# A change to a kernel

A Trainium2 kernel in raw Bass. Each change is traced through the code before it is run; then its result is given, and at the end why.

## The inputs

From the reference program:

~~~python
kernel_name = 'mk_gnn_preln_d4_gnn_r8_953ea3'
~~~

The reference program's inputs, by name, type and shape:

~~~text
x: float32 [12500, 16]
src: int32 [400000]
dst: int32 [400000]
edge_attr_8: float32 [400000, 8]
node_vec1: float32 [12500, 1]
L0_gnn_W1: float32 [16, 96]
L0_gnn_a_src1: float32 [3, 32]
L0_gnn_a_dst1: float32 [3, 32]
L0_gnn_b1: float32 [96]
L0_gnn_W2: float32 [96, 32]
L0_gnn_a_src2: float32 [1, 32]
L0_gnn_a_dst2: float32 [1, 32]
L0_gnn_b2: float32 [32]
L0_gnn_Wf: float32 [32, 16]
L0_gnn_bf: float32 [16]
L1_gnn_W1: float32 [64, 32]
L1_gnn_b1: float32 [64]
L1_gnn_W2: float32 [16, 64]
L1_gnn_b2: float32 [16]
L2_gnn_W_msg_tp: float32 [16, 8, 16]
L2_gnn_W_msg_lin: float32 [16, 16]
L2_gnn_W_upd_tp: float32 [16, 16, 16]
L2_gnn_W_upd_lin: float32 [16, 16]
L3_gnn_pre_w1: float32 [16, 256]
L3_gnn_pre_b1: float32 [256]
L3_gnn_pre_w2: float32 [256, 256]
L3_gnn_pre_b2: float32 [256]
L3_gnn_conv_w: float32 [256, 256]
L3_gnn_conv_b: float32 [256]
L3_gnn_post_w1: float32 [512, 256]
L3_gnn_post_b1: float32 [256]
L3_gnn_post_w2: float32 [256, 16]
L3_gnn_post_b2: float32 [16]
~~~

## The kernel

This version passes the check below. Parts that the changes do not touch are left out, as marked.

~~~python
from contextlib import ExitStack
import concourse.bass as bass
from concourse import mybir
F32 = mybir.dt.float32
I32 = mybir.dt.int32
BF16 = mybir.dt.bfloat16
ALU = mybir.AluOpType
ACT = mybir.ActivationFunctionType
AX = mybir.AxisListType
ds = bass.ds
P = 128
N = 12500
# ... lines 13 to 19 left out
SUB = 25
# ... lines 21 to 23 left out
HID = 256
SETS = 2
PER_SET = 5
assert EP * P == E and NCH * CH == EP
def bcast(ap, shape):
    return ap.to_broadcast(shape)
class Chain:
    def __init__(self, eng, sem, base=0):
        self.eng, self.sem, self.base, self.n = eng, sem, base, 0
    def __call__(self, ins):
        ins.then_inc(self.sem, 1)
        self.n += 1
        self.eng.wait_ge(self.sem, self.base + self.n)
def chunks(eng, count, peel, body, ring=2, tail=0):
    assert (count - peel - tail) % ring == 0
    for k in range(peel):
        body(k, k % ring)
    with eng.Fori(0, (count - peel - tail) // ring) as i:
        for j in range(ring):
            body(i * ring + (peel + j), (peel + j) % ring)
    for k in range(count - tail, count):
        body(k, k % ring)
def held(eng, *values):
    return [v if isinstance(v, int) else eng.snap(v) for v in values]
def first(k, n):
    return isinstance(k, int) and k < n
class Kernel:
# ... lines 51 to 57 left out
    def ps(self, name, shape, ctx):
        self.uid += 1
        return ctx.enter_context(self.nc.psum_tensor(f"{name}_{self.uid}", shape, F32))
    def sem(self, name, ctx):
        self.uid += 1
        s = ctx.enter_context(self.nc.semaphore(f"{name}_{self.uid}"))
        if s.num in self.sem_seen:
            self.sem_old.append(s)
        self.sem_seen.add(s.num)
        return s
# ... lines 68 to 78 left out
    def setup(self):
# ... lines 80 to 83 left out
        self.same = sb("same", [P, EP])
# ... lines 85 to 97 left out
        self.tail = sb("last_rows", [P, HID])
# ... lines 99 to 102 left out
        with ExitStack() as c:
# ... lines 104 to 112 left out
            pq = self.ps("bc", [P, 512], c)
            NB = EP // SUB
            samp = sb("samp", [P, NB], F32, c)
            samples = self.dram("samples", (P, NB))
            with self.block() as block:
# ... lines 118 to 146 left out
                def _(g):
                    g.memset(self.ident[:], 0.0).then_inc(s_pool, 1)
                    g.memset(self.lower[:], 1.0).then_inc(s_pool, 1)
                    g.iota(ioi[:], pattern=[[1, NT + 1]], base=0, channel_multiplier=NT).then_inc(s_pool, 1)
                    g.iota(pi[:], pattern=[[0, 1]], base=0, channel_multiplier=1).then_inc(s_pool, 1)
                    g.wait_ge(s_pool, 4)
                    g.affine_select(out=self.ident[:], in_=self.ident[:], compare_op=ALU.not_equal, fill=1.0,
                                    base=0, pattern=[[-1, P]], channel_multiplier=1).then_inc(s_pool, 1)
                    g.affine_select(out=self.lower[:], in_=self.lower[:], compare_op=ALU.is_gt, fill=0.0,
                                    base=0, pattern=[[-1, P]], channel_multiplier=1).then_inc(s_pool, 1)
                @block.vector
                def _(v):
# ... lines 159 to 163 left out
                    v.tensor_copy(samp[:], dstf[:, 0:EP:SUB]).then_inc(s_dve, 1)
                    v.tensor_copy(self.srcf[:], self.sidx[:])
                    v.tensor_copy(self.dst0_i[:], dsti[:, 0:1])
                    v.memset(self.same[:, 0:1], 0.0)
                    v.tensor_tensor(self.same[:, 1:EP], dstf[:, 1:EP], dstf[:, 0:EP - 1], ALU.is_equal)
# ... lines 169 to 187 left out
            g3 = sb("g3", [P, NT + 1, SUB], I32, c)
            tmp = sb("tmp", [P, NT], F32, c)
            pos = sb("pos", [P, NT], F32, c)
            s_v, s_i, s_g2u = (self.sem(x, c) for x in ("dve_chain", "indices", "samples_used"))
            s_g2, s_g3 = self.dsem("samples_in"), self.dsem("edges_in")
            with self.block() as block:
                @block.vector
                def _(v):
# ... lines 196 to 214 left out
                    for s in range(3):
# ... lines 216 to 219 left out
                        v.sem_inc(s_g2u, 1)
# ... lines 221 to 224 left out
                    g3f = cmp_[:].rearrange("p a b -> p (a b)")[:, 0:(NT + 1) * SUB].rearrange("p (a b) -> p a b", b=SUB)
                    w(v.tensor_tensor(g3f, g3[:], bcast(io[:].unsqueeze(2), [P, NT + 1, SUB]), ALU.is_lt))
                    w(v.tensor_reduce(rp[:], g3f, AX.X, ALU.add))
                    w(v.scalar_tensor_tensor(rp[:], blk_[:], float(SUB), rp[:], ALU.mult, ALU.add))
# ... lines 229 to 238 left out
                def _(g):
# ... lines 240 to 248 left out
                    rows = t["dst"].rearrange("(r c) -> r c", c=SUB)
# ... lines 250 to 252 left out
    def layer_norm(self):
        nc = self.nc
        with ExitStack() as c:
# ... lines 256 to 260 left out
            s_v, s_var, s_std = (self.sem(x, c) for x in ("dve_chain", "variance", "std"))
# ... lines 262 to 284 left out
    def linear(self, X, K, W, M, Y, bias=None, add=False):
# ... lines 286 to 288 left out
        assert groups * GT == NT
        with ExitStack() as c:
            pt = [self.ps(f"xT_ps{b}", [P, 2, 512], c) for b in range(2)]
            py = [self.ps(f"y_ps{b}", [P, 512], c) for b in range(2)]
# ... lines 293 to 295 left out
            s_t, s_c, s_y, s_o = (self.sem(x, c) for x in ("transposed", "copied", "product", "stored"))
            at = lambda b, i: pt[b][0:K, i // 4, (i % 4) * P:(i % 4 + 1) * P]
            loop = dict(peel=2, tail=2 - groups % 2)
            with self.block() as block:
                @block.gpsimd
                def _(pool):
                    def stage(g, b):
                        if not first(g, 2):
                            pool.wait_ge(s_t, g - 1)
                        pool.tensor_copy(xs[b][:], X[:, ds(g * GT, GT), 0:K]).then_inc(s_s, 1)
                    chunks(pool, groups, body=stage, **loop)
                @block.tensor
                def _(pe):
                    def turn(g, b):
                        pe.wait_ge(s_s, g + 1)
                        pe.sem_inc(s_p, 1)
                        if not first(g, 2):
                            pe.wait_ge(s_c, g - 1)
                            pe.sem_inc(s_p, 1)
                        for i in range(GT):
                            last = pe.transpose(at(b, i), xs[b][:, i, :], self.ident[:])
                        last.then_inc(s_t, 1)
                    def product(g, b):
                        if not (isinstance(g, int) and g == groups - 1):
                            turn(g + 1, 1 - b)
# ... lines 321 to 326 left out
                    turn(0, 0)
                    chunks(pe, groups, body=product, **loop)
                @block.scalar
                def _(a):
                    def copy(g, b):
# ... lines 332 to 335 left out
                        last = nc.scalar.activation(xT[b][0:K, 0:n4 * P], pt[b][0:K, 0, 0:n4 * P], ACT.Copy)
                        if GT > 4:
                            last = nc.scalar.activation(xT[b][0:K, 4 * P:GT * P], pt[b][0:K, 1, 0:(GT - 4) * P], ACT.Copy)
                        last.then_inc(s_c, 1)
                    chunks(a, groups, body=copy, **loop)
                @block.vector
                def _(v):
                    def store(g, b):
                        y = Y[:, ds(g * GT, GT), 0:M]
# ... lines 345 to 352 left out
                    chunks(v, groups, body=store, **loop)
# ... lines 354 to 371 left out
    def fixup(self, rows, W, tail, heads=0):
# ... lines 373 to 375 left out
        with ExitStack() as c:
            sb, ps, sem = (lambda n, s, d=F32: self.sb(n, s, d, c)), (lambda n, s: self.ps(n, s, c)), (lambda n: self.sem(n, c))
# ... lines 378 to 380 left out
            S = sb("sums", [P, 1 + P])
# ... lines 382 to 387 left out
            A = ps("transposed", [P, 4, P])
            B = ps("back", [P, 4, P])
            s_v, s_pe, s_vp, s_act, s_va = (sem(x) for x in (
                "dve_chain", "pe_done", "dve_for_pe", "exp_done", "dve_for_act"))
# ... lines 392 to 394 left out
            with self.block() as block:
# ... lines 396 to 408 left out
                def _(pe):
                    for n, (a, m) in enumerate(pieces):
                        pe.wait_ge(s_vp, 2 * n + 1)
                        last = pe.transpose(A[0:m, 0, :], tail[:, a:a + m], self.ident[:])
# ... lines 413 to 416 left out
                        last = pe.transpose(B[:, 0, 0:m], S[0:m, 1:1 + P], self.ident[0:m, 0:m])
# ... lines 418 to 430 left out
                def _(v):
# ... lines 432 to 435 left out
                    if heads:
# ... lines 437 to 439 left out
                        w(v.tensor_copy(heads_of(mx[:]), bcast(tail[:, W:R].unsqueeze(2), [P, heads, F])))
                    v.memset(M[:, 0:1], -BIG)
                    v.memset(S[:, 0:1], 0.0).then_inc(s_vp, 1)
                    for n, (a, m) in enumerate(pieces):
                        v.wait_ge(s_pe, 2 * n + 1)
                        if heads:
# ... lines 446 to 451 left out
                            w(v.tensor_tensor_scan(S[0:m, 1:1 + P], T[0:m, :], U[0:m, :], 0.0, ALU.mult, ALU.add))
                            w(v.tensor_tensor(T[0:m, :], M[0:m, 0:P], nc_[0:m, :], ALU.add))
                            w(v.tensor_scalar(M[0:m, 1:1 + P], T[0:m, :], -BIG, None, ALU.max))
                        else:
                            w(v.tensor_tensor_scan(S[0:m, 1:1 + P], self.flag[0:m, :], A[0:m, 0, :], 0.0, ALU.mult, ALU.add))
                        w(v.tensor_tensor(T[0:m, :], S[0:m, 0:P], self.cont[0:m, :], ALU.mult))
                        v.tensor_copy(S[0:m, 1:1 + P], T[0:m, :]).then_inc(s_vp, 1)
# ... lines 459 to 484 left out
    def gat_edges(self, tab, WT, heads, F, starts, rows, ad_col, histogram):
        nc = self.nc
        W = heads * (F + 1)
        R = W + heads
        with ExitStack() as c:
# ... lines 490 to 492 left out
            G = [sb(f"gathered{b}", [P, CH, WT]) for b in range(2)]
# ... lines 494 to 504 left out
            s_used, s_v, s_e, s_x, s_done, s_pass = (sem(x) for x in (
                "inputs_used", "dve_chain", "exponents_ready", "exp_done", "rows_ready", "pool_passed"))
# ... lines 507 to 510 left out
            if histogram:
# ... lines 512 to 519 left out
                hp = self.ps("histogram", [P, 512], c)
                s_io, s_oh, s_ohu = (sem(x) for x in ("iota", "onehots_ready", "onehots_used"))
                assert NT * P >= N and NT <= P
            with self.block() as block:
                @block.sync
                def _(sp):
                    def load(k, b):
                        at, used = held(sp, k * CH, k - 1)
                        if not first(k, 2):
                            sp.wait_ge(s_used, used)
                        sp.dma_start(IX[b][:], srcv[:, ds(at, CH)]).then_inc(s_ix[b], 16)
                        sp.dma_start(ST[b][:], stv[:, ds(at, CH), :]).then_inc(s_st[b], 16)
                    chunks(sp, NCH, 3, load)
                @block.gpsimd
                def _(g):
                    if histogram:
                        g.iota(ioi[:], pattern=[[1, P]], base=0, channel_multiplier=0).then_inc(s_io, 1)
                    g.indirect_dma_start(D0[:], None, tab, bass.IndirectOffsetOnAxis(ap=self.dst0_i[:], axis=0)).then_inc(s_d0, 16)
                    def gather(k, b):
                        g.wait_ge(s_ix[b], (k - b) * 8 + 16)
                        g.sem_inc(s_pass, 1)
                        for j in range(CH):
                            g.indirect_dma_start(G[b][:, j, :], None, tab, bass.IndirectOffsetOnAxis(
                                ap=IX[b][:, j:j + 1], axis=0)).then_inc(s_g[b], 16)
                    chunks(g, NCH, 3, gather)
                @block.vector
                def _(v):
                    w0 = Chain(v, s_v)
                    v.tensor_scalar(neg[:], self.same[:], 1.0, BIG, ALU.subtract, ALU.mult)
# ... lines 549 to 554 left out
                    K = [0]
# ... lines 556 to 570 left out
                    def compute(k, b):
                        w = Chain(v, s_v, w0.n + k * K[0] if not first(k, 1) else w0.n)
                        sm, ng = self.same[:, ds(k * CH, CH)], neg[:, ds(k * CH, CH)]
# ... lines 574 to 584 left out
                        w(v.tensor_tensor(AD_E(b), AD[b][:], G[b][:, :, 0:heads].rearrange("p c h -> p h c"), ALU.add))
# ... lines 586 to 599 left out
                        for h in range(heads):
                            w(v.tensor_tensor(PR[:], G[b][:, :, heads:heads + F].rearrange("p c f -> p f c"),
# ... lines 602 to 607 left out
                        v.tensor_copy(OUT[b][:, :, W:R], M[b][:, :, 1:1 + CH].rearrange("p h c -> p c h")).then_inc(s_done, 1)
                        v.sem_inc(s_used, 1)
                        if first(k, 1):
                            K[0] = w.n
                        assert w.n == K[0]
                    EE = sb("scores", [P, heads, CH])
                    AD_E = lambda b: EE[:]
                    chunks(v, NCH, 3, compute)
                    v.wait_ge(s_done, NCH)
                    v.tensor_copy(self.tail[:, 0:R], OUT[(NCH - 1) % 2][:, CH - 1, :])
                @block.scalar
                def _(a):
                    def exps(k, b):
                        at = k * CH if isinstance(k, int) else a.snap(k * CH)
                        a.wait_ge(s_e, k + 1)
                        nc.scalar.activation(X[:], X[:], ACT.Exp).then_inc(s_x, 1)
                        a.wait_ge(s_done, k + 1)
                        a.dma_start(outv[:, ds(at, CH), :], OUT[b][:]).then_inc(s_o[b], 16)
                    chunks(a, NCH, 3, exps)
                    for b in range(2):
                        a.wait_ge(s_o[b], 16 * ((NCH + 1 - b) // 2))
                if histogram:
                    @block.tensor
                    def _(pe):
                        def count(k, b):
# ... lines 633 to 641 left out
                        chunks(pe, NCH, 3, count)
# ... lines 643 to 664 left out
        self.fixup(rows, W, self.tail, heads)
    def gat_nodes(self, TN, heads, F, ad_col, rows, S):
        nc = self.nc
        W = heads * (F + 1)
        with ExitStack() as c:
# ... lines 670 to 675 left out
            s_v, s_a, s_x = (self.sem(n, c) for n in ("dve_chain", "exponents_ready", "exp_done"))
            with self.block() as block:
                @block.vector
                def _(v):
# ... lines 680 to 686 left out
                    for h in range(heads):
                        z, s = NE[:, :, h * (F + 1)], NE[:, :, h * (F + 1) + 1:(h + 1) * (F + 1)]
                        o = S[:, :, h * F:(h + 1) * F]
# ... lines 690 to 701 left out
    def selu(self, Y, W):
        nc = self.nc
        lam, alpha = 1.0507009873554805, 1.6732632423543772
        with ExitStack() as c:
            T = self.sb("negative_part", [P, NT, W], F32, c)
            s_v, s_a, s_x = (self.sem(n, c) for n in ("dve_chain", "negative_ready", "exp_done"))
# ... lines 708 to 720 left out
    def layer0(self):
        nc, t = self.nc, self.t
        F2 = 32
        with ExitStack() as c:
# ... lines 725 to 733 left out
            s_w, s_v, s_z = (self.sem(n, c) for n in ("weights_in", "dve_chain", "cleared"))
# ... lines 735 to 804 left out
    def scatter_buffers(self, c, find_first):
        sb, sem = (lambda n, s, d=F32: self.sb(n, s, d, c)), (lambda n: self.sem(n, c))
# ... lines 807 to 816 left out
            o.CNT = sb("earlier", [P, CH])
            o.DT = sb("row_change", [P, CH])
        o.row_ps = [self.ps(f"src_row{b}", [P, 512], c) for b in range(2)]
        o.sum_ps = self.ps("column_sum", [P, 2, 256], c)
        o.s_val, o.s_row, o.s_eq, o.s_sum, o.s_sv, o.s_ixs, o.s_chunk, o.s_pass = (sem(x) for x in (
            "edge_values_ready", "src_rows_ready", "equality_ready", "sums_ready", "sums_copied", "sum_rows_ready",
            "chunk_added", "pool_passed"))
        o.s_add = [self.dsem(f"added{s}") for s in range(SETS)]
        return o
    def scatter_pe(self, pe, o, k):
# ... lines 827 to 837 left out
        for q in range(o.groups):
# ... lines 839 to 847 left out
            last.then_inc(o.s_sum, 1)
            if q + 2 < o.groups:
                rows(q + 2)
    def scatter_dve(self, v, w, o, k, b):
        for q in range(o.groups):
            n = min(4, CH - 4 * q)
            v.wait_ge(o.s_row, k * o.groups + (q + 1))
            if not first(k, 1) or q >= 2:
                v.wait_ge(o.s_sum, k * o.groups + (q - 1))
# ... lines 857 to 864 left out
        if o.find_first:
# ... lines 866 to 869 left out
            w(v.tensor_copy(self.sidx[:, ds(k * CH, CH)], o.IXS[b][:]))
            v.sem_inc(o.s_ixs, 1)
        else:
            v.tensor_copy(o.IXS[b][:], self.sidx[:, ds(k * CH, CH)]).then_inc(o.s_ixs, 1)
    def scatter_act(self, a, o, k, b):
        if not first(k, 2):
            a.wait_ge(o.s_chunk, k - 1)
        for q in range(o.groups):
            n = min(4, CH - 4 * q)
            a.wait_ge(o.s_sum, k * o.groups + (q + 1))
            self.nc.scalar.activation(o.SV[b][:, 4 * q:4 * q + n, :], o.sum_ps[:, q % 2, 0:n * D].rearrange("p (a b) -> p a b", b=D),
                                      ACT.Copy).then_inc(o.s_sv, 1)
    def scatter_pool(self, g, o, k, b):
        g.wait_ge(o.s_ixs, k + 1)
        rounds = CH // PER_SET
        assert rounds % 2 == 1 and SETS == 2
        for q in range(rounds):
            s = (b + q) % SETS
            g.wait_ge(o.s_sv, k * o.groups + -(-(q + 1) * PER_SET // 4))
            g.sem_inc(o.s_pass, 1)
            if not first(k, 1) or q >= SETS:
                g.wait_ge(o.s_add[s], k * (rounds * 8 * PER_SET) + (q - s) * 8 * PER_SET)
                g.sem_inc(o.s_pass, 1)
            if q == 1 and not first(k, 1):
                g.sem_inc(o.s_chunk, 1)
# ... lines 895 to 931 left out
    def layer1(self):
        nc, t = self.nc, self.t
        HD = 64
        W = D + 1
        with ExitStack() as c:
# ... lines 937 to 944 left out
            with ExitStack() as c2:
# ... lines 946 to 949 left out
                s_w, s_v, s_z, s_a, s_x = (self.sem(n, c2) for n in ("weights_in", "dve_chain", "cleared", "degree_ready", "root_ready"))
# ... lines 951 to 995 left out
            with ExitStack() as c2:
# ... lines 997 to 1000 left out
                s_v = self.sem("dve_chain", c2)
# ... lines 1002 to 1010 left out
    def sheaf_edges(self, rows, W1z, W2b, b1, b2):
        nc = self.nc
        W = D + 1
        SG = 8
        CP = 16 * SG
        with ExitStack() as c:
            sb, sem = (lambda n, s, d=F32: self.sb(n, s, d, c)), (lambda n: self.sem(n, c))
            IX = [sb(f"src_index{b}", [P, CH], I32) for b in range(2)]
            G = [sb(f"gathered{b}", [P, CH, W]) for b in range(2)]
# ... lines 1020 to 1035 left out
            tp = self.ps("xyT_ps", [P, 512], c)
            pre = [self.ps(f"hidden_ps{b}", [P, 512], c) for b in range(2)]
            vp = [self.ps(f"vectors_ps{b}", [P, 512], c) for b in range(2)]
# ... lines 1039 to 1042 left out
            (s_used, s_v, s_xy, s_t, s_xt, s_pre, s_r, s_vm, s_vc, s_done, s_pass, s_stu) = (sem(x) for x in (
                "inputs_used", "dve_chain", "src_dst_ready", "transposed", "transposed_copied", "hidden_ready",
                "hidden_copied", "hidden_used", "vectors_copied", "rows_ready",
                "pool_passed", "starts_used"))
# ... lines 1047 to 1051 left out
            with self.block() as block:
                @block.sync
                def _(sp):
                    def load(k, b):
                        at, before, last = held(sp, k * CH, k - 1, k * 1)
                        if not first(k, 2):
                            sp.wait_ge(s_used, before)
                        sp.dma_start(IX[b][:], srcv[:, ds(at, CH)]).then_inc(s_ix[b], 16)
                        if not first(k, 1):
                            sp.wait_ge(s_stu, last)
                        sp.dma_start(ST[:], stv[:, ds(at, CH), :]).then_inc(s_st, 16)
                    chunks(sp, NCH, 3, load)
                @block.gpsimd
                def _(g):
                    g.indirect_dma_start(D0[:], None, self.tab17, bass.IndirectOffsetOnAxis(ap=self.dst0_i[:], axis=0)).then_inc(s_d0, 16)
                    def gather(k, b):
                        g.wait_ge(s_ix[b], (k - b) * 8 + 16)
                        g.sem_inc(s_pass, 1)
                        for j in range(CH):
                            g.indirect_dma_start(G[b][:, j, :], None, self.tab17, bass.IndirectOffsetOnAxis(
# ... lines 1072 to 1074 left out
                    chunks(g, NCH, 3, gather)
# ... lines 1076 to 1078 left out
                def _(pe):
# ... lines 1080 to 1107 left out
                    chunks(pe, NCH, 3, products)
                @block.scalar
                def _(a):
                    def step(k, b):
                        at = k * CH if isinstance(k, int) else a.snap(k * CH)
                        for q in range(SG):
# ... lines 1114 to 1116 left out
                            nc.scalar.activation(XT[:], tp[:], ACT.Copy).then_inc(s_xt, 1)
# ... lines 1118 to 1124 left out
                        a.wait_ge(s_done, k + 1)
                        a.dma_start(outv[:, ds(at, CH), :], OUT[b][:]).then_inc(s_o[b], 16)
                    chunks(a, NCH, 3, step)
# ... lines 1128 to 1130 left out
                def _(v):
# ... lines 1132 to 1136 left out
                    K = [0]
                    def compute(k, b):
                        w = Chain(v, s_v, w0.n + k * K[0] if not first(k, 1) else w0.n)
                        sm = self.same[:, ds(k * CH, CH)]
# ... lines 1141 to 1154 left out
                        v.tensor_copy(srcc[:], self.srcf[:, ds(k * CH, CH)])
                        v.tensor_copy(XY[:, 0:CH, 0:D], G[b][:, :, 1:W]).then_inc(s_xy, 1)
                        w(v.tensor_copy(SN[:], G[b][:, :, 0]))
                        v.sem_inc(s_used, 1)
# ... lines 1159 to 1182 left out
                        if not first(k, 1):
                            v.wait_ge(o.s_sum, k * o.groups)
                        w(v.tensor_tensor(o.VAL[:], Q[:, :, 0:D], bcast(DD[b][:].unsqueeze(2), [P, CH, D]), ALU.mult))
                        v.sem_inc(o.s_val, 1)
# ... lines 1187 to 1192 left out
                        v.sem_inc(s_done, 1)
# ... lines 1194 to 1196 left out
                        assert w.n == K[0]
                    chunks(v, NCH, 3, compute)
                    v.tensor_copy(self.tail[:, 0:D], OUT[(NCH - 1) % 2][:, CH - 1, :])
        self.fixup(rows, D, self.tail)
    def layer2(self):
        nc, t = self.nc, self.t
        NE_ = 8
        W = D + 1
        with ExitStack() as c:
# ... lines 1206 to 1210 left out
            with ExitStack() as c2:
                T17 = self.sb("T17", [P, NT, W], F32, c2)
                s_w, s_v = (self.sem(n, c2) for n in ("weights_in", "dve_chain"))
# ... lines 1214 to 1232 left out
            with ExitStack() as c2:
# ... lines 1234 to 1236 left out
                U = self.sb("update", [P, NT, D], F32, c2)
# ... lines 1238 to 1255 left out
                s_v = self.sem("dve_chain", c2)
# ... lines 1257 to 1262 left out
    def message_edges(self, Wm, NE_):
        nc = self.nc
        W = D + 1
        norm = (D * NE_) ** -0.5
        with ExitStack() as c:
# ... lines 1268 to 1277 left out
            tp = [self.ps(f"outerT_ps{b}", [P, 512], c) for b in range(2)]
            mp = [self.ps(f"message_ps{b}", [P, 512], c) for b in range(2)]
            s_in = [sem(f"inputs_in{b}") for b in range(2)]
            s_used, s_v, s_pm, s_t, s_pt, s_m, s_ms, o.s_src = (sem(x) for x in (
                "inputs_used", "dve_chain", "outer_ready", "transposed", "transposed_copied", "message_ready",
# ... lines 1283 to 1288 left out
            with self.block() as block:
                @block.sync
                def _(sp):
                    def load(k, b):
                        at, used = held(sp, k * CH, k - 1)
                        if not first(k, 2):
                            sp.wait_ge(s_used, used)
                        sp.dma_start(ST[b][:], stv[:, ds(at, CH), :]).then_inc(s_in[b], 16)
                        sp.dma_start(EA[b][:], eav[:, ds(at, CH), :]).then_inc(s_in[b], 16)
                    chunks(sp, NCH, 3, load)
                @block.gpsimd
                def _(g):
                    g.indirect_dma_start(D0[:], None, self.tab17, bass.IndirectOffsetOnAxis(ap=self.dst0_i[:], axis=0)).then_inc(s_d0, 16)
                    chunks(g, NCH, 3, lambda k, b: self.scatter_pool(g, o, k, b))
                @block.tensor
                def _(pe):
# ... lines 1305 to 1322 left out
                    def sums(k, q):
# ... lines 1324 to 1331 left out
                        last.then_inc(o.s_sum, 1)
# ... lines 1333 to 1349 left out
                    chunks(pe, NCH, 3, products)
                @block.scalar
                def _(a):
                    def silu(k, q):
                        n = min(4, CH - 4 * q)
                        a.wait_ge(s_m, k * GR + (q + 1))
                        if q == 0 and not first(k, 1):
                            a.wait_ge(o.s_sum, k * GR)
# ... lines 1358 to 1360 left out
                    def sums_out(k, q, b):
# ... lines 1362 to 1364 left out
                        a.wait_ge(o.s_sum, k * GR + (q + 1))
                        nc.scalar.activation(o.SV[b][:, 4 * q:4 * q + n, :], o.sum_ps[:, q % 2, 0:n * D].rearrange("p (a b) -> p a b", b=D),
                                             ACT.Copy).then_inc(o.s_sv, 1)
                    def step(k, b):
                        for s in range(GR + LAG):
                            if s < GR:
# ... lines 1371 to 1374 left out
                                nc.scalar.activation(PT[s % 2][:, 0:n * P], tp[s % 2][:, 0:n * P], ACT.Copy).then_inc(s_pt, 1)
# ... lines 1376 to 1379 left out
                    chunks(a, NCH, 3, step)
                @block.vector
                def _(v):
                    w0 = Chain(v, s_v)
                    w0(v.memset(XF[1][:], 0.0))
                    K = [0]
                    def compute(k, b):
                        w = Chain(v, s_v, w0.n + k * K[0] if not first(k, 1) else w0.n)
                        sm = self.same[:, ds(k * CH, CH)]
# ... lines 1389 to 1393 left out
                        else:
                            v.wait_ge(o.s_sum, k * GR)
                            w(v.tensor_copy(srcc[:], self.srcf[:, ds(k * CH, CH)]))
                        if first(k, 1):
                            v.tensor_copy(srcc[:], self.srcf[:, ds(k * CH, CH)])
                        if not first(k, 2):
                            v.wait_ge(o.s_chunk, k - 1)
                        v.tensor_copy(o.IXS[b][:], self.sidx[:, ds(k * CH, CH)]).then_inc(o.s_ixs, 1)
# ... lines 1402 to 1404 left out
                        v.sem_inc(o.s_src, 1)
                        for q in range(GR):
# ... lines 1407 to 1412 left out
                            if not first(k, 1) or q >= o.nq:
                                v.wait_ge(o.s_sum, k * GR + (q - o.nq + 1))
# ... lines 1415 to 1417 left out
                        v.sem_inc(s_used, 1)
                        if first(k, 1):
                            K[0] = w.n
                        assert w.n == K[0]
                    chunks(v, NCH, 3, compute)
    def layer3(self):
        nc, t = self.nc, self.t
        with ExitStack() as c:
            sb = lambda n, s: self.sb(n, s, F32, c)
            self.qtab = self.dram("message_table", (NP, HID))
            self.hidden = self.dram("hidden", (NT // 2, P, 2 * 2 * P))
            rows = [self.dram(f"message_rows{h}", (E + 1, HID // 2)) for h in range(2)]
            b = {n: sb(n, [P, 2]) for n in ("pre_b1", "pre_b2", "post_b1")}
            rowb = {"conv_b": sb("conv_b", [1, HID]), "post_b2": sb("post_b2", [1, D])}
# ... lines 1432 to 1451 left out
    def message_table(self, b, rowb, ones):
        nc, t = self.nc, self.t
        groups = NT // 2
        with ExitStack() as c:
            sb, sem, ps = (lambda n, s: self.sb(n, s, F32, c)), (lambda n: self.sem(n, c)), (lambda n: self.ps(n, [P, 2, 2 * P], c))
            w1 = sb("pre_w1", [D, HID])
            w2 = sb("pre_w2", [P, 2, HID])
            wc = sb("conv_w", [P, 2, HID])
# ... lines 1460 to 1463 left out
            q = [sb(f"messages{i}", [P, 2, HID]) for i in range(2)]
            p0, p1, p2, p3 = (ps(f"ps{i}") for i in range(4))
# ... lines 1466 to 1468 left out
            s_sp = sem("sp_passed")
# ... lines 1470 to 1474 left out
            with self.block() as block:
                @block.sync
                def _(sp):
                    for dst, src in ((w1[:], t["L3_gnn_pre_w1"]), (w2[:], halves(t["L3_gnn_pre_w2"])), (wc[:], halves(t["L3_gnn_conv_w"]))):
                        sp.dma_start(dst, src).then_inc(s_w, 16)
                    def store(g, i):
                        at, at2, n_a2, n_q = held(sp, g * 1, g * 2, 2 * g + 2, g + 1)
                        sp.wait_ge(s_a2, n_a2)
                        sp.sem_inc(s_sp, 1)
                        sp.dma_start(hidv[:, ds(at, 1), :], a2[i][:].rearrange("p m n -> p (m n)").unsqueeze(1)).then_inc(s_ho[i], 16)
                        sp.wait_ge(s_q, n_q)
                        sp.sem_inc(s_sp, 1)
                        sp.dma_start(tabv[:, ds(at2, 2), :], q[i][:]).then_inc(s_qo[i], 16)
                    chunks(sp, groups, 3, store)
                    for i in range(2):
                        n = (groups + 1 - i) // 2
                        sp.wait_ge(s_ho[i], 16 * n)
                        sp.wait_ge(s_qo[i], 16 * n)
                @block.gpsimd
                def _(pool):
                    def stage(g, i):
                        if not first(g, 2):
                            pool.wait_ge(s_t, g - 1)
                        pool.tensor_copy(xs[i][:], self.H[:, ds(g * 2, 2), :]).then_inc(s_s, 1)
                    chunks(pool, groups, 3, stage)
                @block.tensor
                def _(pe):
                    pe.wait_ge(s_w, 48)
                    def turn(g, i):
                        pe.wait_ge(s_s, g + 1)
                        if not first(g, 1):
                            pe.wait_ge(s_h, g)
                        pe.sem_inc(s_p, 1)
                        for j in range(2):
                            last = pe.transpose(p0[0:D, 0, j * P:(j + 1) * P], xs[i][:, j, :], self.ident[:])
                        last.then_inc(s_t, 1)
                    def one(g):
                        pe.wait_ge(s_h, g + 1)
                        if not first(g, 1):
                            pe.wait_ge(s_a1, 2 * g)
                        for m in range(2):
                            last = pe.matmul(p1[:, m, :], w1[:, m * P:(m + 1) * P], hT[:], start=True, stop=True)
                        last.then_inc(s_1, 1)
                    def product(g, i):
                        more = not (isinstance(g, int) and g == groups - 1)
                        if more:
                            turn(g + 1, 1 - i)
                        pe.wait_ge(s_a1, 2 * g + 2)
                        if not first(g, 1):
                            pe.wait_ge(s_a2, 2 * g)
                        for m in range(2):
                            for k in range(2):
                                last = pe.matmul(p2[:, m, :], w2[:, k, m * P:(m + 1) * P], a1[:, k, :], start=k == 0, stop=k == 1)
                        last.then_inc(s_2, 1)
                        if more:
                            one(g + 1)
                        pe.wait_ge(s_a2, 2 * g + 2)
                        if not first(g, 1):
                            pe.wait_ge(s_q, g)
                        for j in range(2):
                            for k in range(2):
                                pe.matmul(p3[:, j, :], a2[i][:, k, j * P:(j + 1) * P], wc[:, k, :], start=k == 0, stop=False)
                            last = pe.matmul(p3[:, j, :], ones[:], rowb["conv_b"][:], start=False, stop=True)
                        last.then_inc(s_3, 1)
                    turn(0, 0)
                    one(0)
                    chunks(pe, groups, 2, product, tail=1)
                @block.scalar
                def _(a):
                    def copy(g, i):
                        a.wait_ge(s_t, g + 1)
                        if not first(g, 1):
                            a.wait_ge(s_1, g)
                        nc.scalar.activation(hT[:], p0[0:D, 0, :], ACT.Copy).then_inc(s_h, 1)
                        a.wait_ge(s_1, g + 1)
                        if not first(g, 1):
                            a.wait_ge(s_2, g)
                        for m in range(2):
                            nc.scalar.activation(a1[:, m, :], p1[:, m, :], ACT.Relu, bias=b["pre_b1"][:, m:m + 1]).then_inc(s_a1, 1)
                    chunks(a, groups, 3, copy)
                @block.vector
                def _(v):
                    def evac(g, i):
                        v.wait_ge(s_2, g + 1)
                        if not first(g, 2):
                            v.wait_ge(s_ho[i], (g - i) * 8)
                            v.wait_ge(s_3, g - 1)
                        for m in range(2):
                            v.tensor_scalar(a2[i][:, m, :], p2[:, m, :], b["pre_b2"][:, m:m + 1], None, ALU.add).then_inc(s_a2, 1)
                        v.wait_ge(s_3, g + 1)
                        if not first(g, 2):
                            v.wait_ge(s_qo[i], (g - i) * 8)
                        v.tensor_scalar(q[i][:], p3[:], 0.0, None, ALU.max).then_inc(s_q, 1)
                    chunks(v, groups, 3, evac)
# ... lines 1569 to 1585 stand in the diff
            turn = lambda k, b, per: (k // RING + 1) * per if isinstance(k, int) else k * (per // RING) + (per - b * (per // RING))
            with self.block() as block:
# ... lines 1588 to 1598 stand in the diff
                @block.gpsimd
                def _(g):
                    def gather(k, b):
                        g.wait_ge(s_ix[b], turn(k, b, 16))
                        g.sem_inc(s_pass, 1)
                        for j in range(SUB):
                            g.indirect_dma_start(G[b][:, j, :], None, self.qtab, bass.IndirectOffsetOnAxis(
                                ap=IX[b][:, j:j + 1], axis=0)).then_inc(s_g[b], 16)
# ... lines 1607 to 1637 stand in the diff
                    for b in range(RING):
                        a.wait_ge(s_o[b], 32 * ((count - b + RING - 1) // RING))
        for h in range(2):
            self.fixup(rows[h], HALF, self.tail[:, h * HALF:(h + 1) * HALF])
    def output(self, b, rowb, ones, pw2, rows):
        nc, t = self.nc, self.t
        groups = NT // 2
        with ExitStack() as c:
            sb, sem, ps = (lambda n, s, d=F32: self.sb(n, s, d, c)), (lambda n: self.sem(n, c)), (lambda n: self.ps(n, [P, 2, 2 * P], c))
            w1 = sb("post_w1", [P, 4, HID])
            EI = [sb(f"end_index{i}", [P, 2], I32) for i in range(2)]
            AG = [sb(f"sums{i}", [P, 2, HID]) for i in range(2)]
            HD = [sb(f"hidden{i}", [P, 2, 2 * P]) for i in range(2)]
            aT = sb("sumsT", [P, 2, 2 * P])
            z = sb("hidden3", [P, 2, 2 * P])
            th = [sb(f"tanh{i}", [P, 2, D]) for i in range(2)]
            p0, p1, p2 = (ps(f"ps{i}") for i in range(3))
            s_w, s_ei, s_t, s_aT, s_1, s_z, s_2, s_th, s_x, s_out, s_p = (sem(n) for n in (
                "weights_in", "end_index_staged", "transposed", "sumsT_copied", "hidden_ready", "hidden3_ready", "output_ready",
                "tanh_done", "residual_done", "output_out", "passed"))
            s_sp = sem("sp_passed")
            s_hd = [sem(f"hidden_in{i}") for i in range(2)]
            s_g = [self.dsem(f"sums_in{i}") for i in range(2)]
            hidv = self.hidden.rearrange("g p x -> p g x")
            with self.block() as block:
                @block.sync
                def _(sp):
                    sp.dma_start(w1[:], t["L3_gnn_post_w1"].rearrange("(k p) m -> p k m", p=P)).then_inc(s_w, 16)
                    def load(g, i):
                        at, used = held(sp, g * 1, g - 1)
                        if not first(g, 2):
                            sp.wait_ge(s_1, used)
                            sp.sem_inc(s_sp, 1)
                        sp.dma_start(HD[i][:].rearrange("p m n -> p (m n)").unsqueeze(1), hidv[:, ds(at, 1), :]).then_inc(s_hd[i], 16)
                    chunks(sp, groups, 3, load)
                    sp.wait_ge(s_x, groups)
                    sp.dma_start(self.out[0:FULL * NT, :].rearrange("(p t) d -> p t d", t=NT), self.X[0:FULL, :, :]).then_inc(s_out, 16)
                    sp.dma_start(self.out[FULL * NT:N, :].rearrange("(p t) d -> p t d", p=1), self.X[FULL:FULL + 1, 0:REST, :]).then_inc(s_out, 16)
                    sp.wait_ge(s_out, 32)
                @block.gpsimd
                def _(pool):
                    def gather(g, i):
                        if not first(g, 2):
                            pool.wait_ge(s_t, g - 1)
                            pool.wait_ge(s_g[i], (g - i) * 32)
                        pool.tensor_copy(EI[i][:], self.end_i[:, ds(g * 2, 2)]).then_inc(s_ei, 1)
                        pool.wait_ge(s_ei, g + 1)
                        pool.sem_inc(s_p, 1)
                        for j in range(2):
                            for h in range(2):
                                pool.indirect_dma_start(AG[i][:, j, h * P:(h + 1) * P], None, rows[h], bass.IndirectOffsetOnAxis(
                                    ap=EI[i][:, j:j + 1], axis=0)).then_inc(s_g[i], 16)
                    chunks(pool, groups, 3, gather)
                @block.tensor
                def _(pe):
                    pe.wait_ge(s_w, 16)
                    def turn(g, i):
                        pe.wait_ge(s_g[i], (g - i) * 32 + 64)
                        if not first(g, 1):
                            pe.wait_ge(s_aT, g)
                        for h in range(2):
                            for j in range(2):
                                last = pe.transpose(p0[:, h, j * P:(j + 1) * P], AG[i][:, j, h * P:(h + 1) * P], self.ident[:])
                        last.then_inc(s_t, 1)
                    def product(g, i):
                        pe.wait_ge(s_aT, g + 1)
                        pe.wait_ge(s_hd[i], (g - i) * 8 + 16)
                        if not first(g, 1):
                            pe.wait_ge(s_z, 2 * g)
                        for m in range(2):
                            for k in range(4):
                                src = HD[i][:, k, :] if k < 2 else aT[:, k - 2, :]
                                last = pe.matmul(p1[:, m, :], w1[:, k, m * P:(m + 1) * P], src, start=k == 0, stop=k == 3)
                        last.then_inc(s_1, 1)
                        if not (isinstance(g, int) and g == groups - 1):
                            turn(g + 1, 1 - i)
                        pe.wait_ge(s_z, 2 * g + 2)
                        if not first(g, 1):
                            pe.wait_ge(s_th, g)
                        for j in range(2):
# ... lines 1718 to 1721 left out
                    turn(0, 0)
                    chunks(pe, groups, 2, product, tail=1)
                @block.scalar
                def _(a):
                    def copy(g):
# ... lines 1727 to 1729 left out
                        nc.scalar.activation(aT[:], p0[:], ACT.Copy).then_inc(s_aT, 1)
# ... lines 1731 to 1743 left out
                    chunks(a, groups, 2, act, tail=1)
                @block.vector
                def _(v):
                    def add(g, i):
                        v.wait_ge(s_th, g + 1)
                        x = self.X[:, ds(g * 2, 2), :]
                        v.tensor_tensor(x, x, th[i][:], ALU.add).then_inc(s_x, 1)
                    chunks(v, groups, 3, add)
# ... lines 1752 to 1778 left out
~~~

## The check

Each version is built for the chip and then run in the instruction-level simulator with its race detector on. The run must end, and the outputs must be finite and agree with the reference within bounds. A version can fail by a data race, a semaphore race, a deadlock, NaN or inf, wrong values, a read of memory that it has not written, or a refusal by the build. The simulator fills memory that was never written with NaN and refuses most reads of bytes that still belong to an earlier tile.

## Change 1, to the kernel above

~~~diff
--- before.py
+++ after.py
@@ -1569,17 +1569,22 @@
     def message_sums(self, rows):
         nc = self.nc
         RING = 4
+        HALF = HID // 2
+        BANKS = 6
+        PAIRS = SUB // 2
         count = EP // SUB
-        HALF = HID // 2
+        assert SUB % 2 == 1 and PAIRS % BANKS == 0
         with ExitStack() as c:
             sb, sem = (lambda n, s, d=F32: self.sb(n, s, d, c)), (lambda n: self.sem(n, c))
             IX = [sb(f"src_index{b}", [P, SUB], I32) for b in range(RING)]
             G = [sb(f"gathered{b}", [P, SUB, HID]) for b in range(RING)]
             SM = [sb(f"same{b}", [P, SUB]) for b in range(RING)]
+            S = self.ps("running_sums", [P, BANKS, 2, HID], c)
             s_ix = [sem(f"index_in{b}") for b in range(RING)]
             s_o = [sem(f"rows_out{b}") for b in range(RING)]
             s_g = [self.dsem(f"gathered{b}") for b in range(RING)]
-            s_v, s_done, s_pass, s_sp = sem("dve_chain"), sem("rows_ready"), sem("pool_passed"), sem("sp_passed")
+            s_sm, s_sum, s_copied, s_pass, s_sp = (sem(n) for n in (
+                "same_ready", "sum_ready", "sum_copied", "pool_passed", "sp_passed"))
             srcv = self.t["src"].rearrange("(p c) -> p c", p=P)
             outv = [r[0:E, :].rearrange("(p c) w -> p c w", p=P) for r in rows]
             peel = RING + count % RING
@@ -1588,11 +1593,11 @@
                 @block.sync
                 def _(sp):
                     def load(k, b):
-                        at, stored, done = held(sp, k * SUB, turn(k, b, 32) - 32, k - (RING - 2))
+                        at, stored, taken = held(sp, k * SUB, turn(k, b, 32) - 32, (k - RING + 1) * SUB + 1)
                         if not first(k, RING):
                             sp.wait_ge(s_o[b], stored)
                             sp.sem_inc(s_sp, 1)
-                            sp.wait_ge(s_done, done)
+                            sp.wait_ge(s_sum, taken)
                             sp.sem_inc(s_sp, 1)
                         sp.dma_start(IX[b][:], srcv[:, ds(at, SUB)]).then_inc(s_ix[b], 16)
                     chunks(sp, count, peel, load, RING)
@@ -1607,31 +1612,34 @@
                     chunks(g, count, peel, gather, RING)
                 @block.vector
                 def _(v):
-                    def scan(k, b):
+                    def add(k, b):
                         v.wait_ge(s_g[b], turn(k, b, 16 * SUB))
-                        base = k * (2 * SUB + 1)
-                        if not first(k, 1):
-                            v.wait_ge(s_v, base)
-                        v.tensor_copy(SM[b][:], self.same[:, ds(k * SUB, SUB)]).then_inc(s_v, 1)
+                        base = k * SUB
+                        v.tensor_copy(SM[b][:], self.same[:, ds(k * SUB, SUB)]).then_inc(s_sm, 1)
+                        v.wait_ge(s_sm, k + 1)
+                        slot = lambda j: S[:, (j // 2) % BANKS, j % 2, :]
                         for j in range(SUB):
-                            for h in range(2):
-                                cut = slice(h * HALF, (h + 1) * HALF)
-                                before = G[b][:, j - 1, cut] if j else G[(b - 1) % RING][:, SUB - 1, cut]
-                                if first(k, 1) and j == 0:
-                                    v.tensor_copy(G[b][:, 0, cut], G[b][:, 0, cut]).then_inc(s_v, 1)
-                                    continue
-                                v.wait_ge(s_v, base + (2 * j + h if j else 1))
-                                v.scalar_tensor_tensor(G[b][:, j, cut], before, SM[b][:, j:j + 1], G[b][:, j, cut],
-                                                       ALU.mult, ALU.add).then_inc(s_v, 1)
-                        v.wait_ge(s_v, base + (2 * SUB + 1))
-                        v.sem_inc(s_done, 1)
-                    chunks(v, count, peel, scan, RING)
+                            last = j == SUB - 1
+                            if j % 2 == 0 and not last and (not first(k, 1) or j // 2 >= BANKS):
+                                v.wait_ge(s_copied, k * PAIRS + (j // 2 - BANKS + 1))
+                            if first(k, 1) and j == 0:
+                                v.tensor_copy(slot(0), G[b][:, 0, :]).then_inc(s_sum, 1)
+                                continue
+                            before = slot(j - 1) if j else G[(b - 1) % RING][:, SUB - 1, :]
+                            v.wait_ge(s_sum, base + j)
+                            v.scalar_tensor_tensor(G[b][:, j, :] if last else slot(j), before, SM[b][:, j:j + 1], G[b][:, j, :],
+                                                   ALU.mult, ALU.add).then_inc(s_sum, 1)
+                    chunks(v, count, peel, add, RING)
+                    v.wait_ge(s_sum, count * SUB)
                     v.tensor_copy(self.tail[:], G[(count - 1) % RING][:, SUB - 1, :])
                 @block.scalar
                 def _(a):
                     def store(k, b):
                         at = k * SUB if isinstance(k, int) else a.snap(k * SUB)
-                        a.wait_ge(s_done, k + 1)
+                        for m in range(PAIRS):
+                            a.wait_ge(s_sum, k * SUB + (2 * m + 3))
+                            nc.scalar.activation(G[b][:, 2 * m:2 * m + 2, :], S[:, m % BANKS], ACT.Copy).then_inc(s_copied, 1)
+                        a.wait_ge(s_copied, k * PAIRS + PAIRS)
                         for h in range(2):
                             a.dma_start(outv[h][:, ds(at, SUB), :], G[b][:, :, h * HALF:(h + 1) * HALF]).then_inc(s_o[b], 16)
                     chunks(a, count, peel, store, RING)
~~~

### Trace

1. The hunks in order.
- Hunk 1 adds `BANKS = 6`, `PAIRS = SUB // 2` = 12 and an assert. It adds the PSUM tensor `S` of shape [128, 6, 2, 256] fp32. It replaces `s_v`, `s_done` by `s_sm`, `s_sum`, `s_copied`.
- Hunk 2: the sync engine waits on `s_sum >= (k - RING + 1) * SUB + 1` in place of `s_done >= k - 2` before loading `IX[b]`.
- Hunk 3, vector: the running sum over full 256 columns goes into `slot(j)` in PSUM for j = 0..23 and into `G[b][:, 24, :]` for j = 24. The copy into `SM[b]` increments `s_sm`. A wait on `s_copied` guards bank reuse, and a final wait on `s_sum` precedes the `tail` copy.
- Hunk 3, scalar: twelve copies from `S[:, m % BANKS]` into `G[b][:, 2m:2m+2, :]`, then a wait on `s_copied` and the two stores.

2. Space and legality. 25 % 2 = 1 and 12 % 6 = 0, so the assert holds. `S` takes 6 × 2 × 256 × 4 = 12288 bytes per partition, six banks of eight. Each `S[:, n]` is 2048 bytes, one bank if `S` starts on a bank boundary; the allocator is not printed, and `S` is the only PSUM tensor in this context. The Trainium skill, PSUM — Partial Sum Buffer, permits VectorE writes of 4-byte types and at most one PSUM tensor input. In `scalar_tensor_tensor`, `before` is the only PSUM input for j ≥ 1; `SM[b][:, j:j + 1]` and `G[b][:, j, :]` are in SBUF at partition 0. For j = 0 both tensors are SBUF from partition 0. All operands are legal.

3. Counts. `s_sum` rises by one per column, including the `tensor_copy` at k = 0, j = 0. Column j of chunk k brings it to 25k + j + 1. `v.wait_ge(s_sum, base + j)` therefore waits for column j − 1, and for j = 0 the last column of chunk k − 1. All earlier columns are covered by the chain. `s_copied` rises twelve per chunk: copy m of chunk k gives 12k + m + 1. `s_sm` reaches k + 1 after the `SM[b]` copy, and the wait follows directly, so the pointer scalar is never stale.

4. First reads of `S`. j = 1 reads `slot(0)`, written by the copy at k = 0 or the scan step j = 0. Every `slot(j - 1)` is written by the previous instruction. Copy m reads both halves of bank m % 6, written at j = 2m and 2m + 1.

5. Bank conflict between VectorE and ScalarE? The Trainium skill, PSUM — Partial Sum Buffer, warns that even two reads of one bank collide. Bank (m % 6) is written at j = 2m, 2m + 1 and read at j = 2m + 1, 2m + 2. `a.wait_ge(s_sum, k * SUB + (2 * m + 3))` waits for column 2m + 2 to complete. For k = 0, m = 0 the value is 3: columns 0, 1, 2 are done, and columns 3, 4 use banks 1 and 2. For m = 11 the value is 25k + 25: column 24 reads `slot(23)` in bank 5 and is done. VectorE has left the bank each time.

6. Bank reuse by VectorE. At even j < 24, pair p = j // 2 waits for `s_copied >= 12k + p - 5`. For p = 6, k = 0 the value is 1, copy m = 0 of bank 0. For p = 11 it is 12k + 6, copy m = 5 of bank 5. For k = 1, p = 0 it is 7, copy m = 6 of chunk 0, bank 0. For k = 1, p = 5 it is 12, copy m = 11, bank 5. Each matches the last reader. For k = 0, p < 6 the wait is skipped and the banks are fresh. Odd j stays in the bank already cleared. Only ScalarE increments `s_copied`, from a strict FIFO queue.

7. ScalarE writes into `G[b]`. Copy m overwrites columns 2m and 2m + 1, which VectorE read at j = 2m and 2m + 1; the wait of step 5 covers both. The gather into those columns completed before `v.wait_ge(s_g[b], ...)`, which precedes that `s_sum` value. The stores read all 25 columns: `a.wait_ge(s_copied, k * PAIRS + PAIRS)` covers columns 0..23, and the wait at m = 11 covers column 24.

8. The loosened sync wait. Loading `IX[b]` for chunk k releases the gather into `G[b]`, which held chunk k − 4. Its remaining readers are the stores, covered by `sp.wait_ge(s_o[b], stored)`, and column 0 of chunk k − 3, which reads `G[(b - 1) % RING][:, SUB - 1, :]`. That instruction brings `s_sum` to 25(k − 3) + 1, exactly `taken`; for k = 4 it is 26. The old `IX[b]` was read by the gather of chunk k − 4, finished before its stores. `stored` for k = 4 is (1 + 1) × 32 − 32 = 32, two stores of chunk 0.

9. The removed `v.wait_ge(s_v, base)` ahead of the `SM[b]` copy. The copy for chunk k overwrites `SM[b]`, last read by column 24 of chunk k − 4. Is that write ordered after the read? In chunk k − 3, `v.wait_ge(s_sum, base + j)` at j = 0 already waited for that column. For k = 4 the wait on 25 lies three chunks before the copy, which settles it.

10. Deadlock? VectorE at k = 0, j = 12 needs `s_copied >= 1`, which needs `s_sum >= 3`, long reached. At k = 1, j = 10 it needs 12, which needs `s_sum >= 25`, reached. ScalarE's stores wait only on its own copies. Sync at k = 4 needs `s_sum >= 26`, which depends on chunk 1, loaded without waits. No cycle forms.

11. Values. Each column is `before * same + G`, as before, in fp32 over both halves at once. Column 0 of chunk 0 is a plain copy. No matmul touches `S`, so written-bits play no part. `v.wait_ge(s_sum, count * SUB)` orders the `tail` copy after the last column 24; the concurrent store only reads it, and ScalarE never writes column 24. The values of `EP` and `count` are left out; `peel` is unchanged and at least 4, so `first(k, 1)` and `first(k, RING)` see integers. The waits inside the loop use linear expressions in k, and the builder's register budget is not printed.

12. No fault was found on the printed lines. The riskiest new access is ScalarE's read of bank m % 6 beside VectorE's running chain. It is closed before by `a.wait_ge(s_sum, k * SUB + (2 * m + 3))` and after by `v.wait_ge(s_copied, k * PAIRS + (j // 2 - BANKS + 1))`. The remaining doubt is a build refusal over the many register-valued waits. The version is expected to pass.

Verdict before the run: it passes the check (chance of passing: 80 in 100).

### Result

The version passed the check. It also gave the right result on a Trainium2 chip.

## Why change 1 passed

A near version failed with a data race:

~~~text
PsumBankConflict: PSUM bank conflict (core 0): Activation READ(running_sums_615) and the earlier DVE WRITE(running_sums_615) both use PSUM bank 0, partitions 0-31, and nothing orders them: the earlier instruction is DVE instruction #10882 and engine Activation is only synchronized with DVE instructions through #10881.
[cut]
~~~

From that version to this one:

~~~diff
--- before.py
+++ after.py
@@ -1571,7 +1571,8 @@
         RING = 4
         HALF = HID // 2
-        SLOTS = 10
+        BANKS = 6
+        PAIRS = SUB // 2
         count = EP // SUB
-        assert (RING * SUB) % SLOTS == 0
+        assert SUB % 2 == 1 and PAIRS % BANKS == 0
         with ExitStack() as c:
             sb, sem = (lambda n, s, d=F32: self.sb(n, s, d, c)), (lambda n: self.sem(n, c))
@@ -1579,5 +1580,5 @@
             G = [sb(f"gathered{b}", [P, SUB, HID]) for b in range(RING)]
             SM = [sb(f"same{b}", [P, SUB]) for b in range(RING)]
-            S = self.ps("running_sums", [P, SLOTS, HID], c)
+            S = self.ps("running_sums", [P, BANKS, 2, HID], c)
             s_ix = [sem(f"index_in{b}") for b in range(RING)]
             s_o = [sem(f"rows_out{b}") for b in range(RING)]
@@ -1593,7 +1594,9 @@
                 def _(sp):
                     def load(k, b):
-                        at, stored = held(sp, k * SUB, turn(k, b, 32) - 32)
+                        at, stored, taken = held(sp, k * SUB, turn(k, b, 32) - 32, (k - RING + 1) * SUB + 1)
                         if not first(k, RING):
                             sp.wait_ge(s_o[b], stored)
+                            sp.sem_inc(s_sp, 1)
+                            sp.wait_ge(s_sum, taken)
                             sp.sem_inc(s_sp, 1)
                         sp.dma_start(IX[b][:], srcv[:, ds(at, SUB)]).then_inc(s_ix[b], 16)
@@ -1615,25 +1618,27 @@
                         v.tensor_copy(SM[b][:], self.same[:, ds(k * SUB, SUB)]).then_inc(s_sm, 1)
                         v.wait_ge(s_sm, k + 1)
+                        slot = lambda j: S[:, (j // 2) % BANKS, j % 2, :]
                         for j in range(SUB):
-                            n = b * SUB + j
-                            if not first(k, 1) or j >= SLOTS:
-                                v.wait_ge(s_copied, base + (j - SLOTS + 1))
+                            last = j == SUB - 1
+                            if j % 2 == 0 and not last and (not first(k, 1) or j // 2 >= BANKS):
+                                v.wait_ge(s_copied, k * PAIRS + (j // 2 - BANKS + 1))
                             if first(k, 1) and j == 0:
-                                v.tensor_copy(S[:, 0, :], G[b][:, 0, :]).then_inc(s_sum, 1)
+                                v.tensor_copy(slot(0), G[b][:, 0, :]).then_inc(s_sum, 1)
                                 continue
+                            before = slot(j - 1) if j else G[(b - 1) % RING][:, SUB - 1, :]
                             v.wait_ge(s_sum, base + j)
-                            v.scalar_tensor_tensor(S[:, n % SLOTS, :], S[:, (n - 1) % SLOTS, :], SM[b][:, j:j + 1], G[b][:, j, :],
+                            v.scalar_tensor_tensor(G[b][:, j, :] if last else slot(j), before, SM[b][:, j:j + 1], G[b][:, j, :],
                                                    ALU.mult, ALU.add).then_inc(s_sum, 1)
                     chunks(v, count, peel, add, RING)
                     v.wait_ge(s_sum, count * SUB)
-                    v.tensor_copy(self.tail[:], S[:, (count * SUB - 1) % SLOTS, :])
+                    v.tensor_copy(self.tail[:], G[(count - 1) % RING][:, SUB - 1, :])
                 @block.scalar
                 def _(a):
                     def store(k, b):
                         at = k * SUB if isinstance(k, int) else a.snap(k * SUB)
-                        for j in range(SUB):
-                            a.wait_ge(s_sum, k * SUB + (j + 1))
-                            nc.scalar.activation(G[b][:, j, :], S[:, (b * SUB + j) % SLOTS, :], ACT.Copy).then_inc(s_copied, 1)
-                        a.wait_ge(s_copied, k * SUB + SUB)
+                        for m in range(PAIRS):
+                            a.wait_ge(s_sum, k * SUB + (2 * m + 3))
+                            nc.scalar.activation(G[b][:, 2 * m:2 * m + 2, :], S[:, m % BANKS], ACT.Copy).then_inc(s_copied, 1)
+                        a.wait_ge(s_copied, k * PAIRS + PAIRS)
                         for h in range(2):
                             a.dma_start(outv[h][:, ds(at, SUB), :], G[b][:, :, h * HALF:(h + 1) * HALF]).then_inc(s_o[b], 16)
~~~

The place most open to failure is the sharing of PSUM banks between VectorE's running sum and ScalarE's copies. The deciding rule comes from the Trainium skill, PSUM — Partial Sum Buffer: two engines on the same bank and quadrant at once collide, even at different addresses and even read against read. The message applies the same rule.

In the near version `S` is `[P, SLOTS, HID]`, 1024 bytes a slot, so slots 0 and 1 share bank 0. Its copy of column 0 waits only on `a.wait_ge(s_sum, k * SUB + (j + 1))`, value 1. VectorE's next instruction, column 1, writes slot 1 in that bank. The message fits: ScalarE is synchronized through #10881, and the conflicting write is #10882, likely column 1.

This version gives each pair of columns a whole bank, `S[:, (j // 2) % BANKS, j % 2, :]`, and copies it after `a.wait_ge(s_sum, k * SUB + (2 * m + 3))`. That value covers column 2m + 2, the last VectorE read of the bank. VectorE returns only after `v.wait_ge(s_copied, k * PAIRS + (j // 2 - BANKS + 1))`. Column 24 goes to `G[b]`, so the next chunk's column 0 reads SBUF, and `sp.wait_ge(s_sum, taken)` holds the regather until that read is done.

The trace in hindsight. Step 5 decided it, with step 6 closing bank reuse; the values 3, 25k + 25, 7, 12 and `taken` = 26 recount correctly. Step 2 rested on an unprinted allocator for `S` starting on a bank boundary, and step 11 on the left-out `EP`, `count` and register budget. The pass settles the build doubt of step 12 over register-valued waits, and the run with the race detector found no bank conflict.

To carry over. When a change moves a VectorE running chain into PSUM and another engine copies it out, map each slot to its 2 KiB bank and check that the copy waits for the last VectorE access to that bank, including the next step's read of the previous slot.
